# A change to a kernel

A Trainium2 kernel in raw Bass. Each change is traced through the code before it is run; then its result is given, and at the end why.

## The inputs

From the reference program:

~~~python
kernel_name = 'mk_prb_d1_jaxref_r4_87b623'
~~~

The reference program's inputs, by name, type and shape:

~~~text
L0_attn_x: float32 [16, 512, 256]
L0_attn_Wq: float32 [256, 256]
L0_attn_bq: float32 [256]
L0_attn_Wk: float32 [256, 256]
L0_attn_bk: float32 [256]
L0_attn_Wv: float32 [256, 256]
L0_attn_bv: float32 [256]
L0_attn_Wo: float32 [256, 256]
L0_attn_bo: float32 [256]
L0_ffn_gate_w: float32 [8, 256]
L0_ffn_beta: float32 [8]
L0_ffn_gate_proj_w: float32 [8, 256, 512]
L0_ffn_up_proj_w: float32 [8, 256, 512]
L0_ffn_down_proj_w: float32 [8, 512, 256]
L0_ffn_shared_gate_w: float32 [1, 256, 512]
L0_ffn_shared_up_w: float32 [1, 256, 512]
L0_ffn_shared_down_w: float32 [1, 512, 256]
~~~

## The kernel

This version passes the check below. Parts that the changes do not touch are left out, as marked.

~~~python
from contextlib import ExitStack
import concourse.bass as bass
from concourse import mybir
F32 = mybir.dt.float32
F32R = mybir.dt.float32r
BF16 = mybir.dt.bfloat16
F16 = mybir.dt.float16
U32 = mybir.dt.uint32
I32 = mybir.dt.int32
ALU = mybir.AluOpType
ACT = mybir.ActivationFunctionType
AX = mybir.AxisListType
# ... lines 13 to 19 left out
def moe_attention_layer(nc, x, wq_t, wk_t, wv_t, wo_t, bq, bk, bv, bo, gate_t, beta,
                        gate_w, up_w, down_w, sh_gate, sh_up, sh_down, out):
    B, S, D = x.shape
    E = gate_w.shape[0]
    M = gate_w.shape[2]
    KD = D // P
    MC = M // P
    T = S // P
    NT = B * T
    H = 16
    DH = D // H
    SCALE = 1.0 / float(DH) ** 0.5
    HG = 4
    G = H // HG
# ... lines 34 to 43 left out
    of = out.rearrange("b s d -> (b s) d")
# ... lines 45 to 50 left out
    with ctx:
# ... lines 52 to 57 left out
        split_arena = sb("split_arena", [P, SPLIT_WORDS], F32R)
# ... lines 59 to 73 left out
        before = sb("before", [P, P], BF16)
# ... lines 75 to 94 left out
        def hold(eng, semaphore, value):
            eng.wait_ge(semaphore, value)
            eng.sem_inc(s_passed, 1)
        def after(eng, semaphore, value):
            if not (isinstance(value, int) and value <= 0):
                eng.wait_ge(semaphore, value)
        def hold_after(eng, semaphore, value):
            if not (isinstance(value, int) and value <= 0):
                hold(eng, semaphore, value)
        def is_first(b):
            return isinstance(b, int) and b == 0
        def projected(eng):
            eng.drain().then_inc(s_proj, 1)
            eng.wait_ge(s_proj, 4)
# ... lines 109 to 252 left out
        def at(t, r, q, k):
            b = t + k
            if isinstance(b, int) and not 0 <= b < B:
# ... lines 256 to 259 left out
        def store_qk(sp, b, v, which=(0, 1)):
# ... lines 261 to 353 left out
        def p_tensor(pe):
# ... lines 355 to 378 left out
            def prefix(b):
                pe.wait_ge(p_mb, b + 1)
                pe.wait_ge(p_xlo, min(b + 3, B) if isinstance(b, int) else b + 3)
# ... lines 382 to 412 left out
            def turn(t, r, q):
# ... lines 414 to 433 left out
                if b is not None:
                    if isinstance(b, int) and b == 0:
# ... lines 436 to 450 left out
        def p_scalar(act):
# ... lines 452 to 455 left out
            def normalise(b, u, n):
                v = u % 2
                g, k = GROUP_OF[b]
                act.wait_ge(p_ln, LN * g + LN)
                after(act, p_xst[v], 16 * pairs(u, n))
                after(act, p_tr, b - 1)
                for a in range(T):
                    last = act.activation(p_xn[:, v, a, :], p_x[:, u, a, :], ACT.Identity,
                                          bias=shifted[:, g % 2, k * T + a:k * T + a + 1],
                                          scale=rstd[:, g % 2, k * T + a:k * T + a + 1])
                last.then_inc(p_xnr, 1)
                act.wait_ge(p_xnr, b + 1)
                act.dma_start(xn_d[ds(b * S, S), :].rearrange("(a p) d -> p a d", p=P),
                              p_xn[:, v, :, :]).then_inc(p_xst[v], 16)
# ... lines 470 to 500 left out
            def turn(t, r, q):
# ... lines 502 to 505 left out
                if old[0] is not None:
                    if isinstance(t, int) and t == 2:
# ... lines 508 to 520 left out
                if later[0] is not None:
                    normalise(*later)
                if isinstance(t, int) and t == -2:
# ... lines 524 to 530 left out
        def p_vector(dve):
# ... lines 532 to 545 left out
            def variance(g):
# ... lines 547 to 551 left out
                dve.tensor_tensor(part[:, 1, 0:w], m0, m1, ALU.subtract)
# ... lines 553 to 575 left out
            def choose(b, u):
                logits = p_v[:, u % 2, :, D:L]
                then, k = chain(p_rt, RT, b)
                if isinstance(b, int) and b == 0:
# ... lines 580 to 599 left out
            def allot(b):
# ... lines 601 to 611 left out
                then(dve.tensor_tensor(start[:, :], upto, need[:, :], ALU.subtract))
                then(dve.scalar_tensor_tensor(out=offset[:, :], in0=start[:, :], scalar=float(BLK), in1=behind[:, :],
                                              op0=ALU.mult, op1=ALU.subtract))
# ... lines 615 to 628 left out
            def rows_lo(b, u):
                for c in range(KD):
                    dve.wait_ge(p_xhi, 2 * b + c + 1)
                    last = dve.tensor_tensor(p_xt[:, u, 1, c, :], psum[:, c, :],
                                             p_xt[:, u, 0, c, :].bitcast(F32), ALU.subtract)
                last.then_inc(p_xlo, 1)
            def proj_lo(b, u, k):
                for m in range(KD):
                    dve.wait_ge(p_hi, 4 * b + 2 * k + m + 1)
                    dve.scalar_tensor_tensor(out=p_qk[:, u % 2, k, 1, m, :], in0=psum[:, 2 + 2 * k + m, :],
                                             scalar=bqk[:, k, m:m + 1],
                                             in1=p_qk[:, u % 2, k, 0, m, :].bitcast(F32),
                                             op0=ALU.add, op1=ALU.subtract).then_inc(p_lo, 1)
# ... lines 642 to 656 left out
            def split_weights():
                for n in range(2):
                    dve.wait_ge(s_whi, n + 1)
                    dve.tensor_tensor(wqk[:, 1, n, :, :].rearrange("p k n -> p (k n)"), wqk_raw[:, n, :],
                                      wqk[:, 0, n, :, :].rearrange("p k n -> p (k n)").bitcast(F32),
                                      ALU.subtract).then_inc(s_wlo, 1)
                dve.wait_ge(s_whi, 3)
                dve.tensor_tensor(wvg[:, 1, :, :], wvg_raw[:, :, :], wvg[:, 0, :, :].bitcast(F32),
                                  ALU.subtract).then_inc(s_wlo, 1)
# ... lines 666 to 703 left out
            def run_places():
# ... lines 705 to 718 left out
                dve.tensor_tensor(bare_at[:, 1:2], unit_id[:, 1:2], solo_at[:, 1:2], ALU.subtract)
# ... lines 720 to 756 left out
            def turn(t, r, q):
# ... lines 758 to 768 left out
                if isinstance(t, int) and t == -2:
# ... lines 770 to 773 left out
                if isinstance(t, int) and t == B:
# ... lines 775 to 787 left out
                if done[0] is not None and not (isinstance(t, int) and t == B):
# ... lines 789 to 854 left out
        def is_last(i):
            return isinstance(i, int) and i == ROUNDS
# ... lines 857 to 860 left out
        def run(i, k):
            if k == len(RUNS):
                i, k = i + 1, 0
            if is_last(i):
# ... lines 865 to 871 left out
        def over_runs(eng, body):
            with eng.Fori(0, ROUNDS - 1) as i:
# ... lines 874 to 881 left out
        b_h = split_take(2, MC, S)
        split_take(2 * 3 * 1024)
        b_cx = split_take(2, KD, S)
# ... lines 885 to 891 left out
        b_hf = plain_take(2, S)
# ... lines 893 to 896 left out
        b_uc = plain_take(2, S)
        b_zb = plain_take(2, S)
# ... lines 899 to 917 left out
        def c_sync(sp):
# ... lines 919 to 946 left out
            def body(i, k):
                if is_last(i):
# ... lines 949 to 959 left out
                if isinstance(i, int) and k == 2:
                    zero_bare()
                if isinstance(i, int) and k == 3:
                    load_shared()
            over_runs(sp, body)
        def c_gpsimd(pool):
# ... lines 966 to 975 left out
            def down_lo(i, k):
# ... lines 977 to 979 left out
                pool.tensor_tensor(c_w[:, v, 1, 2, :], c_raw[:, 2, :], c_w[:, v, 0, 2, :].bitcast(F32),
                                   ALU.subtract).then_inc(c_dlo, 1)
# ... lines 982 to 996 left out
            def body(i, k):
                if is_last(i):
# ... lines 999 to 1002 left out
                if not (isinstance(n, int) and n == NRUN - 2):
# ... lines 1004 to 1009 left out
        def c_tensor(pe):
# ... lines 1011 to 1019 left out
            def body(i, k):
# ... lines 1021 to 1033 left out
                if not is_last(i):
# ... lines 1035 to 1044 left out
        def c_scalar(act):
# ... lines 1046 to 1068 left out
            def body(i, k):
# ... lines 1070 to 1072 left out
                more = not is_last(i)
# ... lines 1074 to 1092 left out
                if isinstance(i, int) and i == ROUNDS - 1 and k == 2:
# ... lines 1094 to 1101 left out
        def c_vector(dve):
            def w_lo(v, piece, n):
                dve.wait_ge(c_whi, 3 * n + piece + 1)
                dve.tensor_tensor(c_w[:, v, 1, piece, :], c_raw[:, piece, :], c_w[:, v, 0, piece, :].bitcast(F32),
                                  ALU.subtract).then_inc(c_wlo, 1)
            def x_lo(v, n, wide):
                cols = S if wide else S // 2
                for c in range(KD):
                    dve.wait_ge(c_xhi, 2 * n + c + 1)
                    last = dve.tensor_tensor(c_xt[:, v, 1, c, 0:cols], psum[:, 4 + c, 0:cols],
                                             c_xt[:, v, 0, c, 0:cols].bitcast(F32), ALU.subtract)
                last.then_inc(c_xlo, 1)
            def shared_lo(j):
                dve.wait_ge(b_whi, j + 1)
                dve.scalar_tensor_tensor(out=b_w[:, 1, j, :], in0=b_raw[:, j, :], scalar=(0.5 if j == 2 else 1.0),
                                         in1=b_w[:, 0, j, :].bitcast(F32),
                                         op0=ALU.mult, op1=ALU.subtract).then_inc(b_wlo, 1)
# ... lines 1119 to 1124 left out
            dve.tensor_tensor(wo[:, 1, :, :], wo_raw[:, :, :], wo[:, 0, :, :].bitcast(F32), ALU.subtract)
# ... lines 1126 to 1131 left out
            def body(i, k):
# ... lines 1133 to 1135 left out
                more = not is_last(i)
                def hid_lo(m):
                    dve.wait_ge(c_hhi, 4 * n + m + 1)
                    dve.tensor_tensor(c_h[:, u, 1, m, 0:cols], c_hf[:, m % 2, 0:cols],
                                      c_h[:, u, 0, m, 0:cols].bitcast(F32), ALU.subtract).then_inc(c_hlo, 1)
# ... lines 1141 to 1174 left out
        b_hhi = sem("b_hidden_hi")
        b_hlo = sem("b_hidden_lo")
# ... lines 1177 to 1186 left out
        b_zl = [sem(f"b_denominators_moved{s}") for s in range(2)]
        b_ul = [sem(f"b_sums_moved{s}") for s in range(2)]
        b_rc = sem("b_reciprocal")
        b_rs = sem("b_reciprocal_stored")
        b_zbl = [sem(f"b_reciprocal_spread{c}") for c in range(2)]
        b_uz = sem("b_normalised")
        b_cs = sem("b_context_summed")
        b_chi = sem("b_context_hi")
        b_clo = sem("b_context_lo")
        b_yy = sem("b_rows_projected")
        b_stg = sem("b_staged")
        b_vts = sem("b_value_total_staged")
        b_ga = [sem(f"b_gathered{half}") for half in range(2)]
        b_sc = sem("b_routed_scaled")
        b_f = sem("b_routed_added")
        b_fin = sem("b_result_half_ready")
        b_st = sem("b_result_stored")
        LAG_TM, LAG_M, LAG_T, LAG_SEL, LAG_V, LAG_U = 5, 6, 8, 10, 14, 15
        LAG_RC, LAG_RS, LAG_SP, LAG_N, LAG_CH, LAG_CL = 17, 18, 19, 21, 22, 23
        def turns(eng, turn):
            turn(0)
            turn(1)
            with eng.Fori(2, B - 1) as t:
                turn(t)
            for t in range(B - 1, B + 2):
                turn(t)
        def valid(b):
            return not isinstance(b, int) or 0 <= b < B
        def due(t, h, lag):
            b = t + (h - lag) // H
            return (b, (h - lag) % H) if valid(b) else (None, None)
        def due_group(t, h, lag):
            b, r = due(t, h, lag)
            return (b, r // 4) if r is not None and r % 4 == 0 else (None, None)
        def due_chunk(t, h, lag):
            b, g = due_group(t, h, lag)
            return (b, g // 2) if g is not None and g % 2 == 1 else (None, None)
        def step_due(t, h, first):
            b, m = t - 1 + (h - first) // H, (h - first) % H
            return (b, m // 2) if m < 2 * MC and m % 2 == 0 and valid(b) else (None, None)
        def chunk_due(t, h):
            if h == 1 and valid(t - 2):
                return t - 2, 3
            if h in (11, 13, 15) and valid(t - 1):
                return t - 1, (h - 11) // 2
            return None, None
        def b_sync(sp):
            def load_v(b, g):
                s = g % 2
                hold_after(sp, b_vc, 4 * b + g - 1)
                sp.dma_start(b_vd[:, s, :, :], v_d[ds(b, 1), :, :, g * 64:(g + 1) * 64].rearrange(
                    "o p a c -> p (o a) c")).then_inc(b_ldv[s], 16)
            def store_reciprocal(b, c):
                hold(sp, b_rc, 2 * b + c + 1)
                sp.dma_start(rz_d[c, :, :].rearrange("h (k s) -> (h k) s", s=64), b_rz[0:64, c, :]).then_inc(b_rs, 16)
            def spread_reciprocal(b, c):
                hold(sp, b_rs, 16 * (2 * b + c) + 16)
                sp.dma_start(b_zb[:, c, :], rz_d[c, :, :].unsqueeze(1).to_broadcast([2 * HG, DH, S])
                             ).then_inc(b_zbl[c], 16)
            def turn(t):
                for h in range(H):
                    b, c = due_chunk(t, h, LAG_RS)
                    if b is not None:
                        store_reciprocal(b, c)
                    b, c = due_chunk(t, h, LAG_SP)
                    if b is not None:
                        spread_reciprocal(b, c)
                    if h in (3, 7) and valid(t):
                        load_qk(sp, t, (h + 5) // 4)
                    if h in (11, 15) and valid(t + 1):
                        load_qk(sp, t + 1, h // 15)
                    b, g = due_group(t, h, 7)
                    if b is not None:
                        load_v(b, g)
                    if h == 8 and valid(t):
                        hold_after(sp, b_tr, 2 * t)
                        sp.dma_start(b_x[:, :, :], xn_d[ds(t * S, S), :].rearrange("(a p) d -> p a d", p=P)
                                     ).then_inc(b_ldx, 16)
                    if h == 10 and valid(t - 1):
                        hold_after(sp, b_st, 16 * (t - 1))
# ... lines 1267 to 1272 stand in the diff
                v = b_pt[:, g % 2, 2 * p:2 * p + 2, :, :].rearrange("p r k s -> p (r k) s")
                pool.affine_select(out=v[:, 0:16:2, :], in_=v[:, 0:16:2, :], compare_op=ALU.is_ge, fill=0.0,
                                   base=0, pattern=[[0, 8], [1, P]], channel_multiplier=-1)
# ... lines 1276 to 1294 stand in the diff
                    hold(pool, b_f, 6 * b - 2 + 2 * half)
                if k == 0:
                    hold(pool, b_stg, b + 1)
                pool.indirect_dma_start(b_y[:, n, a, :], None, y_d,
                                        bass.IndirectOffsetOnAxis(b_ix[:, a, n:n + 1], 0)
                                        ).then_inc(b_ga[half], 16)
            def add_bias(b, half):
                v = b_o[:, 2 * half:2 * half + 2, :]
                pool.wait_ge(b_ldo, 16 * b + 16)
                pool.tensor_tensor(v, v, bo_sb[:, :].unsqueeze(1).to_broadcast([P, 2, D]), ALU.add).then_inc(b_f, 1)
            def add_routed(b, half, n):
                v = b_o[:, 2 * half:2 * half + 2, :]
                pool.wait_ge(b_sc, 8 * b + 4 * half + 4)
                pool.wait_ge(b_f, 6 * b + (half + 1 if n == 0 else 2 * half + 3))
                pool.tensor_tensor(v, v, b_y[:, n, 2 * half:2 * half + 2, :], ALU.add).then_inc(b_f, 1)
            def turn(t):
                for h in range(H):
                    b, r = due(t, h, LAG_SEL)
# ... lines 1313 to 1326 stand in the diff
                        gather(t - 1, h - 4)
                    if h in (13, 15) and valid(t - 1):
                        add_bias(t - 1, (h - 13) // 2)
                    if h == 15 and valid(t - 1):
                        for n in range(2):
                            add_routed(t - 1, 0, n)
            pool.wait_ge(c_dlo, NRUN)
            pool.wait_ge(b_wlo, 3)
            pool.memset(b_pt[:, :, :, 7, :].rearrange("p s r k -> p (s r) k"), 0.0).then_inc(b_zeroed, 1)
            pool.memset(b_v[:, :, :, :, 1].rearrange("p s a c -> p (s a c)"), 1.0).then_inc(b_zeroed, 1)
            pool.wait_ge(b_zeroed, 2)
            turns(pool, turn)
        def b_tensor(pe):
            def scores(b, r):
                g, p, half = r // 4, r % 4 // 2, r % 2
                if r % 4 == 0:
                    pe.wait_ge(b_ldqk[g], 128 * b + 128)
                for par in range(2):
                    rows = slice(64 * par, 64 * par + 48)
                    after(pe, b_mx, 32 * b + 2 * r + par - 1)
                    for i in (2 * half, 2 * half + 1):
                        cols = P if i == 0 else 2 * P
                        last = pe.matmul(psum[:, par, (i % 2) * 2 * P:(i % 2) * 2 * P + cols],
                                         b_q[rows, g, p, i * P:(i + 1) * P],
                                         b_k[rows, g, p, (i + 1) * P - cols:(i + 1) * P],
                                         start=True, stop=True)
                    last.then_inc(b_s, 1)
            def turn_maxima(b, g):
                pe.wait_ge(b_mx, 32 * b + 8 * g + 8)
                after(pe, b_nlo, 4 * b + g)
                if g == 0:
                    after(pe, b_xlo, 2 * b - 1)
                pe.transpose(psum[:, 5, 0:P], b_nm[:, g % 2, :], ident[:, :]).then_inc(b_nt, 1)
            def scores_t(b, r):
                g, p, half = r // 4, r % 4 // 2, r % 2
                if r % 4 == 0:
                    pe.wait_ge(b_ldm[g % 2], 16 * (2 * b + g // 2) + 16)
                    pe.wait_ge(b_ldl[g % 2], 16 * (2 * b + g // 2) + 16)
                after(pe, b_ex, 32 * b + 2 * r)
                for j in (2 * half, 2 * half + 1):
                    for par in range(2):
                        rows = slice(64 * par, 64 * par + 50)
                        cols = P if j == T - 1 else 2 * P
                        last = pe.matmul(psum[:, 2 + par, (j % 2) * 2 * P:(j % 2) * 2 * P + cols],
                                         b_k[rows, g, p, j * P:(j + 1) * P],
                                         b_q[rows, g, p, j * P:j * P + cols],
                                         start=True, stop=True)
                        if j % 2 == 1:
                            last.then_inc(b_t, 1)
            def values(b, g):
                s = g % 2
                if is_first(b) and g == 0:
                    pe.wait_ge(b_zeroed, 2)
                pe.wait_ge(b_vc, 4 * b + g + 1)
                pe.wait_ge(b_sel, 8 * b + 2 * g + 2)
                after(pe, b_ue, 4 * b + g)
                if g == 2:
                    pe.wait_ge(b_xlo, 2 * b + 2)
                for j in range(T):
                    n = 1 if j == T - 1 else 2
                    for r in range(HG):
                        last = pe.matmul(psum[32 * r:32 * r + 32, 4, j * P:(j + n) * P],
                                         b_v[:, s, j, DH * r:DH * (r + 1), :].rearrange("p d w -> p (d w)"),
                                         b_pt[:, s, r, 2 * j:2 * j + n, :],
                                         start=(j == 0), stop=(j == T - 1), skip_group_check=True)
                last.then_inc(b_pv, 1)
            def turn_rows(b, c):
                if c == 0:
                    pe.wait_ge(b_ldx, 16 * b + 16)
                    pe.wait_ge(b_nlo, 4 * b + 4)
                else:
                    pe.wait_ge(b_ue, 4 * b + 2)
                for a in range(T):
                    last = pe.transpose(psum[:, 5 - c, a * P:(a + 1) * P],
                                        b_x[:, a, c * P:(c + 1) * P], ident[:, :])
                last.then_inc(b_tr, 1)
            def gate_or_up(b, m, n):
                if n == 0:
                    if m == 0:
                        pe.wait_ge(b_xlo, 2 * b + 2)
# ... lines 1407 to 1419 left out
            def project_hidden(b, m, a):
                out = psum[:, 7 - a // 2, (a % 2) * D:(a % 2 + 1) * D]
                if a == 0:
                    pe.wait_ge(b_hlo, 4 * b + m + 1)
# ... lines 1424 to 1427 left out
                split_products(pe, out, [(lambda part: b_h[:, part, m, a * P:(a + 1) * P],
                                          lambda part: b_w[:, part, 2, m * D:(m + 1) * D])],
                               begins=(m == 0 and a % 2 == 0), ends=False)
            def project_context(b, c, a):
                out = psum[:, 7 - a // 2, (a % 2) * D:(a % 2 + 1) * D]
                if a == 0:
                    pe.wait_ge(b_clo, 2 * b + c + 1)
                last = split_products(pe, out, [(lambda part: b_cx[:, part, c, a * P:(a + 1) * P],
# ... lines 1436 to 1445 left out
            def turn(t):
                for h in range(H):
# ... lines 1448 to 1466 left out
        def b_scalar(act):
# ... lines 1468 to 1496 left out
            def copy_sums(b, g):
                act.wait_ge(b_pv, 4 * b + g + 1)
                after(act, b_zl[g % 2], 16 * (2 * b + g // 2))
                after(act, b_ul[g % 2], 16 * (2 * b + g // 2))
# ... lines 1501 to 1503 left out
                if g % 2 == 0:
                    after(act, b_clo, 2 * b + c - 1)
                act.dma_start(b_zc[at:at + 32, c, :], b_u[1:P:32, g % 2, :]).then_inc(b_zl[g % 2], 16)
                act.dma_start(b_uc[2 * at:2 * at + 64, c, :], b_u[0:P:2, g % 2, :]).then_inc(b_ul[g % 2], 16)
            def context_hi(b, c):
                act.wait_ge(b_uz, 2 * b + c + 1)
                act.wait_ge(b_vts, b + 1)
                act.activation(b_uc[:, c, :], b_uc[:, c, :], ACT.Identity, bias=b_vt[:, c:c + 1]).then_inc(b_cs, 1)
                act.wait_ge(b_cs, 2 * b + c + 1)
                act.copy(b_cx[:, 0, c, :], b_uc[:, c, :]).then_inc(b_chi, 1)
# ... lines 1514 to 1517 left out
            def hidden_hi(b, m):
                act.wait_ge(b_mul, 4 * b + m + 1)
                act.copy(b_h[:, 0, m, :], b_hf[:, m % 2, :]).then_inc(b_hhi, 1)
# ... lines 1521 to 1532 left out
            def stage_total(b):
                after(act, b_clo, 2 * b)
# ... lines 1535 to 1541 left out
            def turn(t):
                for h in range(H):
# ... lines 1544 to 1558 left out
                    b, m = chunk_due(t, h)
# ... lines 1560 to 1563 left out
                    if h == 5 and valid(t - 1):
                        stage_total(t - 1)
                    if h in (4, 5) and valid(t - 1):
                        rows_hi(t - 1, h - 4)
                    b, c = due_chunk(t, h, LAG_CH)
                    if b is not None:
                        context_hi(b, c)
                    for k in {12: (0, 1, 2), 14: (3, 4)}.get(h, ()):
                        if valid(t - 1):
                            scale_routed(t - 1, k)
                    for k in {0: (5, 6), 1: (7,)}.get(h, ()):
                        if valid(t - 2):
                            scale_routed(t - 2, k)
                    if h == 9 and valid(t - 2):
                        act.wait_ge(b_fin, 2 * (t - 2) + 2)
                        act.dma_start(of[ds((t - 2) * S, S), :].rearrange("(a p) d -> p a d", p=P),
                                      b_o[:, :, :]).then_inc(b_st, 16)
                    b, g = due_group(t, h, LAG_M)
                    if b is not None:
                        maxima_lo_out(b, g)
            turns(act, turn)
            act.wait_ge(b_st, 16 * B)
        def b_vector(dve):
            def masked_max(b, r):
                g, p, half = r // 4, r % 4 // 2, r % 2
                for par in range(2):
                    hold(dve, b_s, 32 * b + 2 * r + par + 1)
                    for i in (2 * half, 2 * half + 1):
                        cols, at = (P if i == 0 else 2 * P), (i % 2) * 2 * P
                        col = p * 4 + i
                        last = dve.tensor_tensor_reduce(
                            b_junk[:, 2 * par + i % 2, 0:cols], psum[:, par, at:at + cols],
                            mask[:, 2 * P - cols:2 * P], -1.0, 3e38, ALU.add, ALU.min,
                            b_nm[:, g % 2, 8 * par + col:8 * par + col + 1])
                    last.then_inc(b_mx, 1)
            def maxima_lo(b, g):
                dve.wait_ge(b_nhi, 4 * b + g + 1)
                after(dve, b_ldl[g % 2], 16 * (2 * b + g // 2))
                dve.tensor_tensor(b_m[0:16, g % 2, 1, :], psum[0:16, 5, 0:P],
                                  b_m[0:16, g % 2, 0, :].bitcast(F32), ALU.subtract).then_inc(b_nlo, 1)
            def gate_factor(b, m):
                dve.wait_ge(b_silu, 4 * b + m + 1)
                after(dve, b_mul, 4 * b + m)
                dve.scalar_tensor_tensor(out=b_gg[:, :], in0=b_sg[:, :], scalar=1.0, in1=psum[:, 7, :],
                                         op0=ALU.add, op1=ALU.mult).then_inc(b_gt, 1)
            def hidden(b, m):
                dve.wait_ge(b_up, 4 * b + m + 1)
                dve.wait_ge(b_gt, 4 * b + m + 1)
                after(dve, b_hlo, 4 * b + m - 1)
                dve.tensor_tensor(b_hf[:, m % 2, :], psum[:, 6, :], b_gg[:, :], ALU.mult).then_inc(b_mul, 1)
            def reciprocals(b, c):
                for s in range(2):
                    dve.wait_ge(b_zl[s], 16 * (2 * b + c) + 16)
                after(dve, b_rs, 16 * (2 * b + c - 1))
                dve.reciprocal(b_rz[0:64, c, :], b_zc[0:64, c, :]).then_inc(b_rc, 1)
            def rows_lo(b, c):
                dve.wait_ge(b_xhi, 2 * b + c + 1)
                dve.tensor_tensor(b_xt[:, 1, c, :], psum[:, 5 - c, :],
                                  b_xt[:, 0, c, :].bitcast(F32), ALU.subtract).then_inc(b_xlo, 1)
            def finish(b, half):
                dve.wait_ge(b_yy, 4 * b + 2 * half + 2)
                dve.wait_ge(b_f, 6 * b + 2 * half + 4)
                v = b_o[:, 2 * half:2 * half + 2, :].rearrange("p a d -> p (a d)")
                dve.tensor_tensor(v, psum[:, 7 - half, :], v, ALU.add).then_inc(b_fin, 1)
            def turn(t):
                for h in range(H):
                    b, r = due(t, h, 0)
                    if b is not None:
                        masked_max(b, r)
                    b, g = due_group(t, h, LAG_M)
                    if b is not None:
                        maxima_lo(b, g)
                    b, m = step_due(t, h, 10)
                    if b is not None:
                        hidden(b, m)
                    b, m = step_due(t, h, 9)
                    if b is not None:
                        gate_factor(b, m)
                    b, c = due_chunk(t, h, LAG_RC)
                    if b is not None:
# ... lines 1644 to 1649 stand in the diff
            turns(dve, turn)
        @block.sync
        def _(sp):
            p_sync(sp)
            c_sync(sp)
            b_sync(sp)
        @block.gpsimd
        def _(pool):
            p_gpsimd(pool)
            c_gpsimd(pool)
            b_gpsimd(pool)
        @block.scalar
        def _(act):
            p_scalar(act)
            projected(act)
            c_scalar(act)
            b_scalar(act)
        @block.vector
        def _(dve):
            p_vector(dve)
            projected(dve)
            c_vector(dve)
            b_vector(dve)
        @block.tensor
        def _(pe):
            p_tensor(pe)
            projected(pe)
            c_tensor(pe)
            b_tensor(pe)
def kernel(**inputs):
    import numpy as _np
    import concourse.bacc as _bacc
    from concourse.bass_utils import run_bass_kernel_spmd as _run
    pre = {n: _np.asarray(a) for n, a in inputs.items()}
    laid = {
        "x": pre["L0_attn_x"],
        "wq_t": pre["L0_attn_Wq"].T, "wk_t": pre["L0_attn_Wk"].T,
        "wv_t": pre["L0_attn_Wv"].T, "wo_t": pre["L0_attn_Wo"].T,
        "bq": pre["L0_attn_bq"], "bk": pre["L0_attn_bk"], "bv": pre["L0_attn_bv"], "bo": pre["L0_attn_bo"],
        "gate_t": pre["L0_ffn_gate_w"].T, "beta": pre["L0_ffn_beta"],
        "gate_w": pre["L0_ffn_gate_proj_w"], "up_w": pre["L0_ffn_up_proj_w"],
        "down_w": pre["L0_ffn_down_proj_w"],
        "sh_gate": pre["L0_ffn_shared_gate_w"], "sh_up": pre["L0_ffn_shared_up_w"],
        "sh_down": pre["L0_ffn_shared_down_w"],
    }
    nc = _bacc.Bacc("TRN2", target_bir_lowering=False, num_devices=1)
    arrays, args = {}, []
    for name, a in laid.items():
        a = _np.ascontiguousarray(a)
        arrays[f"in_{name}"] = a
        args.append(nc.dram_tensor(f"in_{name}", a.shape, mybir.dt.from_np(a.dtype), kind="ExternalInput").ap())
    args.append(nc.dram_tensor("out_0", pre["L0_attn_x"].shape, F32, kind="ExternalOutput").ap())
    moe_attention_layer(nc, *args)
    r = _run(nc, [arrays], core_ids=[0])
    return r.results[0]["out_0"]
~~~

## The check

Each version is built for the chip and then run in the instruction-level simulator with its race detector on. The run must end, and the outputs must be finite and agree with the reference within bounds. A version can fail by a data race, a semaphore race, a deadlock, NaN or inf, wrong values, a read of memory that it has not written, or a refusal by the build. The simulator fills memory that was never written with NaN and refuses most reads of bytes that still belong to an earlier tile.

## Change 1, to the kernel above

~~~diff
--- before.py
+++ after.py
@@ -1267,6 +1267,21 @@
                         sp.dma_start(b_o[:, :, :], xf[ds((t - 1) * S, S), :].rearrange("(a p) d -> p a d", p=P)
                                      ).then_inc(b_ldo, 16)
             turns(sp, turn)
+        def normalise(eng, b, c):
+            for s in range(2):
+                eng.wait_ge(b_ul[s], 16 * (2 * b + c) + 16)
+            eng.wait_ge(b_zbl[c], 16 * b + 16)
+            eng.tensor_tensor(b_uc[:, c, :], b_uc[:, c, :], b_zb[:, c, :], ALU.mult).then_inc(b_uz, 1)
+        def context_lo(eng, b, c):
+            eng.wait_ge(b_chi, 2 * b + c + 1)
+            eng.tensor_tensor(b_cx[:, 1, c, :], b_uc[:, c, :], b_cx[:, 0, c, :].bitcast(F32),
+                               ALU.subtract).then_inc(b_clo, 1)
+        def hidden_lo(eng, b, m):
+            eng.wait_ge(b_hhi, 4 * b + m + 1)
+            eng.tensor_tensor(b_h[:, 1, m, :], b_hf[:, m % 2, :], b_h[:, 0, m, :].bitcast(F32),
+                               ALU.subtract).then_inc(b_hlo, 1)
+        def last_batch(b):
+            return isinstance(b, int) and b == B - 1
         def b_gpsimd(pool):
             def zero_masked(b, g, p):
                 hold(pool, b_ex, 32 * b + 8 * g + 4 * p + 4)
@@ -1276,19 +1291,6 @@
                 pool.affine_select(out=v[:, 1:16:2, :], in_=v[:, 1:16:2, :], compare_op=ALU.is_ge, fill=0.0,
                                    base=0, pattern=[[0, 8], [-1, P]], channel_multiplier=1
                                    ).then_inc(b_sel, 1)
-            def normalise(b, c):
-                for s in range(2):
-                    pool.wait_ge(b_ul[s], 16 * (2 * b + c) + 16)
-                pool.wait_ge(b_zbl[c], 16 * b + 16)
-                pool.tensor_tensor(b_uc[:, c, :], b_uc[:, c, :], b_zb[:, c, :], ALU.mult).then_inc(b_uz, 1)
-            def context_lo(b, c):
-                pool.wait_ge(b_chi, 2 * b + c + 1)
-                pool.tensor_tensor(b_cx[:, 1, c, :], b_uc[:, c, :], b_cx[:, 0, c, :].bitcast(F32),
-                                   ALU.subtract).then_inc(b_clo, 1)
-            def hidden_lo(b, m):
-                pool.wait_ge(b_hhi, 4 * b + m + 1)
-                pool.tensor_tensor(b_h[:, 1, m, :], b_hf[:, m % 2, :], b_h[:, 0, m, :].bitcast(F32),
-                                   ALU.subtract).then_inc(b_hlo, 1)
             def gather(b, k):
                 half, a, n = k // 4, k // 2, k % 2
                 if k % 4 == 0 and not is_first(b):
@@ -1313,14 +1315,14 @@
                     if b is not None and r % 2 == 0:
                         zero_masked(b, r // 4, r % 4 // 2)
                     b, c = due_chunk(t, h, LAG_N)
-                    if b is not None:
-                        normalise(b, c)
+                    if b is not None and not last_batch(b):
+                        normalise(pool, b, c)
                     b, c = due_chunk(t, h, LAG_CL)
-                    if b is not None:
-                        context_lo(b, c)
+                    if b is not None and not last_batch(b):
+                        context_lo(pool, b, c)
                     b, m = chunk_due(t, h - 1) if h > 0 else chunk_due(t - 1, H - 1)
-                    if b is not None:
-                        hidden_lo(b, m)
+                    if b is not None and not last_batch(b):
+                        hidden_lo(pool, b, m)
                     if h in (3, 5) and valid(t - 2):
                         add_routed(t - 2, 1, (h - 3) // 2)
                     if 4 <= h < 12 and valid(t - 1):
@@ -1644,6 +1646,15 @@
                         reciprocals(b, c)
                     if h in (4, 5) and valid(t - 1):
                         rows_lo(t - 1, h - 4)
+                    b, c = due_chunk(t, h, LAG_N)
+                    if b is not None and last_batch(b):
+                        normalise(dve, b, c)
+                    b, c = due_chunk(t, h, LAG_CL)
+                    if b is not None and last_batch(b):
+                        context_lo(dve, b, c)
+                    b, m = chunk_due(t, h - 1) if h > 0 else chunk_due(t - 1, H - 1)
+                    if b is not None and last_batch(b):
+                        hidden_lo(dve, b, m)
                     if h in (7, 8) and valid(t - 2):
                         finish(t - 2, h - 7)
             dve.wait_ge(b_nz, 1)
~~~

### Trace

1. Hunks in order.
   - Hunk 1 lifts `normalise`, `context_lo` and `hidden_lo` to a shared scope with an `eng` argument, and adds `last_batch(b)`. They touch `b_uc`, `b_zb`, `b_cx`, `b_h`, `b_hf` and increment `b_uz`, `b_clo`, `b_hlo`.
   - Hunk 2 deletes the Pool-local versions.
   - Hunk 3 makes Pool skip the three for b = B-1.
   - Hunk 4 makes Vector run them for b = B-1, after `rows_lo` and before `finish`.
   - No buffer, bank or semaphore is added.

2. Is every batch handled exactly once? `turns` runs 0, 1, a Fori over t from 2 to B-2, then integers B-1, B, B+1. With `LAG_N` = 21, b = t + (h-21)//16. Inside the Fori, b is symbolic and at most B-3, so `last_batch` is False on both engines, as it should be. b = B-1 first arises in turn B, an integer. Chunk 0 (r=4): h = 25-16 = 9 of turn B. Chunk 1 (r=12): h=1 of turn B+1. `context_lo` (lag 23): h=11 of B and h=3 of B+1. `hidden_lo`: h=12 and 14 of B, then h=0 and 2 of B+1. Pool's and Vector's tests are complements, so the totals stay 2B, 2B and 4B.

3. Are the operands legal on Vector? All are SBUF tensors starting at partition 0; `tensor_tensor` with MULT or SUBTRACT and an F32R output is already issued there, for instance in `rows_lo`. Both inputs start in one quadrant, so the Trainium skill's quadrant hang does not arise. `p_scalar` defines its own local `normalise`, which shadows the shared one only inside that function.

4. Two engines now increment `b_uz`. Could Vector's increment for (B-1, 0) satisfy a wait meant for Pool's (B-2, 1)? Scalar's `context_hi(B-2,1)` waits `b_uz` >= 2B-2; Pool produces it in turn B, h=1. Vector's increment comes at turn B, h=9. `copy_sums(B-1,0)` by itself demands only `b_clo` >= 2B-3, which is (B-2,0).
   Earlier on Vector stands `finish(B-2,0)` at h=7: `dve.wait_ge(b_yy, 4 * b + 2 * half + 2)`. `b_yy` counts projected rows; `project_context(B-2,1,a)` is preceded by `pe.wait_ge(b_clo, 2 * b + c + 1)` = 2B-2. That follows Pool's `context_lo(B-2,1)`, which follows `b_chi`, hence Scalar's satisfied `b_uz` wait. Vector's increment is therefore after both the Pool increment and that wait.

5. Same question for `b_clo`. Older waits are PE's 2B-2 and Scalar's 2B-2, the latter in `copy_sums(B-1,2)` (turn B, h=7) and `stage_total(B-1)` (h=5). PE's is behind `b_yy`. Vector's `context_lo(B-1,0)` waits `b_chi` >= 2B-1, which Scalar raises at h=10, after its own h=5 and h=7 waits. Value 2B-1 can then come only from Vector.

6. Same question for `b_hlo`. Pool's last is `hidden_lo(B-2,3)`, turn B, h=2, value 4B-4. PE's `project_hidden(B-2,3,·)` waits for it and contributes to the rows behind `b_yy`. Vector's first increment is at h=12, after `finish` at h=7 and 8. Vector's own `after(dve, b_hlo, 4 * b + m - 1)` for `hidden(B-1,0)` asks 4B-5, already met by Pool.

7. Can Vector block itself on hidden chunks? Order in turn B: `hidden(0)` h=10, `hidden(1)` then `hidden_lo(0)` h=12, `hidden(2)` then `hidden_lo(1)` h=14; turn B+1: `hidden(3)` then `hidden_lo(2)` h=0, `hidden_lo(3)` h=2. `hidden(1)` needs `b_hlo` >= 4b. `hidden(2)` needs 4b+1, given by `hidden_lo(0)` two steps earlier. `hidden(3)` needs 4b+2, given at h=14. Each producer precedes its consumer in program order.

8. Can PE and Vector form a cycle: PE waiting for `hidden_lo(0)` before issuing up(1), while Vector at h=12 waits `b_up` for chunk 1 first? The PE turn body is left out. The banks answer most of it: gate is read from `psum[:, 7, :]`, up from `psum[:, 6, :]`, whole banks, and `project_hidden` accumulates over m in those same banks 7 and 6. Interleaving with later gates would destroy the sums, so the passing order has every gate and up of a batch before `project_hidden(b,0)`. The cycle has no edge from up(1) to `hidden_lo(0)`.

9. Vector against Scalar and SP. `normalise(B-1,0)` at h=9 needs `b_zbl[0]`: Vector's `reciprocals` at h=5, SP store h=6, spread h=7; all earlier. `b_ul` is from `copy_sums(B-1,1)` at h=3. Scalar's h=9 wait for `b_fin` is served by `finish` at h=7 and 8. `context_hi` at h=10 has its `b_uz` from h=9. For chunk 1: `copy_sums` h=11, `reciprocals` h=13, store h=14, spread h=15, `normalise` h=1, `context_hi` h=2, `context_lo` h=3, then `finish(B-1,0)` h=7. No back edge.

10. Data hazards on Vector. The skill warns that same-engine read-after-write needs a semaphore. `hidden_lo` reads `b_hf` written by Vector's `hidden`, but through `b_mul`, Scalar's `hidden_hi` and `b_hhi`, so completion is waited for. `context_lo` reads `b_uc` after Scalar's `b_cs`/`b_chi`. Overwriting `b_hf[m%2]` is held by `b_hlo`. Overwriting `b_cx[:, 1, c, :]` follows PE's last reads of batch B-2, by Vector's two `b_yy` waits. Overwriting `b_h[:, 1, m, :]` follows `b_up` of B-1, PE having finished the earlier projection in order.

11. What do Pool's missing waits free? Remaining Pool work for B-1 is `zero_masked`, `gather`, `add_bias`, `add_routed`, each carrying its own `b_ex`, `b_stg`, `b_f`, `b_ldo`, `b_sc` waits. None names `b_uc`, `b_cx` or `b_h`. `finish` still waits `b_f` for 6b+4 and 6b+6, all raised by Pool, whichever engine made the context.

12. Weighing: the riskiest new access is Vector's `b_uz` increment for (B-1,0), with Pool as former producer. It is closed by `dve.wait_ge(b_yy, ...)` in `finish(B-2,0)`. The remaining doubt is the unprinted PE and Scalar order. The forecast is a pass.

Verdict before the run: it passes the check (chance of passing: 85 in 100).

### Result

The version passed the check. It also gave the right result on a Trainium2 chip.

## Why change 1 passed

A near version failed with a data race:

~~~text
RaceCondition: Single-core race (core 0)
WRITE(split_arena) without proper synchronization with prior op READ(split_arena) which is PE instruction #5053, but this WRITE is only synchronized with PE instructions through #5030. The current op is SDMA packets on HWDGE queue of SP (qSPDynamicHW) engines 0,1,2,3,4,5,6,7,8,9,10,11,12,13,14,15 (#248 on engine 0).
Prior Instruction I-10976 :  PE Matmult out=[dt.float32@psum_set+3072:[[4096, 128], [1, 256]]] in=[dt.float32r@split_arena_set+9216:[[29696, 128], [1, 256]], dt.float32r@split_arena_set+23552:[[29696, 128], [1, 128]]] start_tensor_calc=False stop_tensor_calc=False tile_size=(128, 128) tile_position=(0, 0) 
[cut]
~~~

From that version to this one:

~~~diff
--- before.py
+++ after.py
@@ -1281,5 +1281,5 @@
             eng.tensor_tensor(b_h[:, 1, m, :], b_hf[:, m % 2, :], b_h[:, 0, m, :].bitcast(F32),
                                ALU.subtract).then_inc(b_hlo, 1)
-        def is_last(b):
+        def last_batch(b):
             return isinstance(b, int) and b == B - 1
         def b_gpsimd(pool):
@@ -1316,11 +1316,11 @@
                         zero_masked(b, r // 4, r % 4 // 2)
                     b, c = due_chunk(t, h, LAG_N)
-                    if b is not None and not is_last(b):
+                    if b is not None and not last_batch(b):
                         normalise(pool, b, c)
                     b, c = due_chunk(t, h, LAG_CL)
-                    if b is not None and not is_last(b):
+                    if b is not None and not last_batch(b):
                         context_lo(pool, b, c)
                     b, m = chunk_due(t, h - 1) if h > 0 else chunk_due(t - 1, H - 1)
-                    if b is not None and not is_last(b):
+                    if b is not None and not last_batch(b):
                         hidden_lo(pool, b, m)
                     if h in (3, 5) and valid(t - 2):
@@ -1648,11 +1648,11 @@
                         rows_lo(t - 1, h - 4)
                     b, c = due_chunk(t, h, LAG_N)
-                    if b is not None and is_last(b):
+                    if b is not None and last_batch(b):
                         normalise(dve, b, c)
                     b, c = due_chunk(t, h, LAG_CL)
-                    if b is not None and is_last(b):
+                    if b is not None and last_batch(b):
                         context_lo(dve, b, c)
                     b, m = chunk_due(t, h - 1) if h > 0 else chunk_due(t - 1, H - 1)
-                    if b is not None and is_last(b):
+                    if b is not None and last_batch(b):
                         hidden_lo(dve, b, m)
                     if h in (7, 8) and valid(t - 2):
~~~

The easiest break is a name. `b_sync`, `c_sync` and the others run only inside the `@block` functions, after every `def` at their level has executed. Python looks up a closure's name at call time. An earlier `def is_last(i)`, returning `i == ROUNDS`, serves `run` and the `body` functions of the c phase. The new predicate is a separate name, `def last_batch(b)`, so those tests keep their meaning. This rule comes from the code and Python scoping.

The near version wrote `def is_last(b)` at the same level, with `b == B - 1`. It rebound the name for the c phase too, so tests such as `if is_last(i):` and `more = not is_last(i)` compared `i` with B - 1 instead of ROUNDS. Its run reports an SP-queue DMA write into `split_arena` synchronized with PE only through #5030, while PE #5053 reads it. That the reader belongs to the c phase, with a load no longer held behind it, is likely: the message names no phase, and parts of those bodies are left out.

The moved work also holds. Pool and Vector test complementary conditions. Vector's first `b_uz` increment for B-1 follows `finish(B-2, 0)`, whose `b_yy` wait lies behind PE's `b_clo` wait of 2B-2. `b_hf` and `b_uc` come back through Scalar's `b_hhi` and `b_chi`.

The trace in hindsight. The forecast was right. Steps 4 to 7 and 10 decided it: producer handoff, Vector's own order and read-after-write through Scalar. The gap is the names: step 3 checked only `normalise` for shadowing, and no step compared `last_batch` with the existing `is_last`, the fault of the near version. The increments of `b_yy` (steps 4 to 6, 10), the turn that issues `copy_sums` (steps 5, 9) and the PE order in step 8 rested on left-out lines. The pass settles these doubts for the simulator, and the chip gave the right result.

To carry over. When a change adds a helper at a level shared by several phases whose bodies run later, compare its name with every existing one there: a second `def` silently changes the earlier callers. Then check that the new increments follow the former producer's last increment and the waits on it.
